# A change to a kernel

A Trainium2 kernel in raw Bass. Each change is traced through the code before it is run; then its result is given, and at the end why.

## The inputs

From the reference program:

~~~python
kernel_name = 'mk_recurrent_d2_jaxref_r8_f5a789'
~~~

The reference program's inputs, by name, type and shape:

~~~text
L0_attn_hidden_states: float32 [8, 1024, 128]
L0_attn_in_proj_w: float32 [512, 128]
L0_attn_conv_w: float32 [256, 4]
L0_attn_conv_b: float32 [256]
L0_attn_x_proj_w: float32 [96, 256]
L0_attn_dt_proj_w: float32 [256, 64]
L0_attn_dt_proj_b: float32 [256]
L0_attn_A_log: float32 [256, 16]
L0_attn_D: float32 [256]
L0_attn_out_proj_w: float32 [128, 256]
L0_ffn_expert_sel: float32 [16, 128]
L0_ffn_keys: float32 [16, 128, 32]
L0_ffn_values: float32 [16, 32, 128]
L0_ffn_route_scale: float32 [1]
L1_attn_W_left: float32 [256, 128]
L1_attn_conv_w: float32 [256, 1, 4]
L1_attn_conv_b: float32 [256]
L1_attn_W_delta: float32 [256, 256]
L1_attn_b_delta: float32 [256]
L1_attn_W_B: float32 [16, 256]
L1_attn_W_C: float32 [16, 256]
L1_attn_A_log: float32 [16]
L1_attn_W_right: float32 [256, 128]
L1_attn_ln_g: float32 [256]
L1_attn_ln_b: float32 [256]
L1_attn_W_out: float32 [128, 256]
L1_ffn_gate_w: float32 [8, 128]
L1_ffn_gate_b: float32 [8]
L1_ffn_expert_bias: float32 [8]
L1_ffn_w1: float32 [8, 128, 512]
L1_ffn_b1: float32 [8, 512]
L1_ffn_w2: float32 [8, 512, 128]
L1_ffn_b2: float32 [8, 128]
~~~

## The kernel

This version passes the check below. Parts that the changes do not touch are left out, as marked.

~~~python
from contextlib import ExitStack
import concourse.bass as bass
from concourse import mybir
ALU = mybir.AluOpType
ACT = mybir.ActivationFunctionType
AX = mybir.AxisListType
F32 = mybir.dt.float32
I32 = mybir.dt.int32
BF16 = mybir.dt.bfloat16
EXP_LN = "natural_log_exp_and_others"
P = 128
SEQS, LEN, DM = 8, 1024, 128
CH = 2
HALF = LEN // 2
TILES = LEN // P
NS = 16
UNITS = 2 * NS
TAPS = 4
RANK = 64
E0, K0, EH = 16, 4, 32
E1, FF = 8, 512
FB = FF // P
BLOCKS = LEN // P + E1 - 1
LAG = 2
AHEAD = 3
# ... lines 26 to 30 left out
def at_least(eng, sem, value):
    if isinstance(value, int) and value <= 0:
        return
    eng.wait_ge(sem, value)
def build(nc, T, out):
    ctx = ExitStack()
    with ctx:
        def sb(name, shape, dt=F32):
            return ctx.enter_context(nc.sbuf_tensor(name, shape, dt))
        def pb(name, n=512):
            return ctx.enter_context(nc.psum_tensor(name, [P, n], F32))
        def sem(name):
            return ctx.enter_context(nc.semaphore(name))
        x1_dram = T["x1"]
        ident = sb("ident", [P, P])
        part_rows = sb("part_rows", [96, 2 * NS])
        spread = sb("spread", [96, 2 * NS, P], BF16)
        in_w = sb("in_w", [P, 4 * P])
        conv_w = [sb(f"conv_w{l}", [P, CH, TAPS]) for l in range(2)]
        conv_b = [sb(f"conv_b{l}", [P, CH]) for l in range(2)]
        x_w = sb("x_w", [P, CH, RANK + 2 * NS])
        dt_w = sb("dt_w", [RANK, CH * P])
# ... lines 53 to 58 stand in the diff
        values = sb("values", [P, 4, DM])
        route = sb("route", [P, 1])
        delta_w = sb("delta_w", [P, CH, CH * P])
        side_w = sb("side_w", [P, 4 * P])
# ... lines 63 to 69 stand in the diff
        expert_bias = sb("expert_bias", [P, E1])
        before = sb("before", [P, P], BF16)
        ones = sb("ones", [P, P], BF16)
        tile_sizes = sb("tile_sizes", [P, E1, E1])
        tile_numbers = sb("tile_numbers", [P, BLOCKS, E1])
        idle = sb("idle", [P, 2])
        small = sb("small", [P, 4, 2 * NS])
        x_tok = sb("x_tok", [P, TILES, DM])
        x_back = sb("x_back", [P, TILES, DM])
        sum_tok = sb("sum_tok", [P, TILES, DM])
        g_tok = [sb(f"g_tok{q}", [P, TILES, DM]) for q in range(2)]
        stats = sb("stats", [P, TILES, 6])
        mv = sb("mv", [P, TILES, 2])
        rstd = sb("rstd", [P, TILES])
# ... lines 84 to 90 stand in the diff
        proj_rows = sb("proj_rows", [RANK + 2 * NS, LEN])
        parts = [sb(f"parts{q}", [96, LEN], BF16) for q in range(2)]
        rest = u[0:2 * NS, 0, :]
        mid = sb("mid", [2 * NS, LEN], BF16)
# ... lines 95 to 100 left out
        expert = [sb(f"expert{j}", [P, 2 * FF + FB + DM]) for j in range(2)]
# ... lines 102 to 107 left out
        block_y = [sb(f"block_y{j}", [P, DM]) for j in range(2)]
# ... lines 109 to 119 left out
        block_expert = [sb(f"block_expert{j}", [P, BLOCKS], I32) for j in range(2)]
        decay = [sb(f"decay{j}", [P, LEN]) for j in range(4)]
        hs = [sb(f"hs{j}", [P, LEN]) for j in range(2)]
        c_sb = [sb(f"c_sb{j}", [P, LEN]) for j in range(4)]
        weighted = [sb(f"weighted{j}", [P, LEN]) for j in range(4)]
        c_dram = [nc.dram_tensor(f"c_rows{q}", (NS, LEN), F32, kind="Internal").ap() for q in range(2)]
        sp_a = [x_tok[:, :, :].rearrange("p a b -> p (a b)"), xn[:, :, :].rearrange("p a b -> p (a b)")]
        sp_e = [conv_in[:, 0, TAPS:TAPS + LEN], sum_tok[:, :, :].rearrange("p a b -> p (a b)")]
        sp_t = conv_in[:, 1, TAPS:TAPS + LEN]
        one_col = hs[0][:, 0:CH * P].rearrange("p (c d) -> p c d", c=CH)
# ... lines 130 to 136 stand in the diff
        loaded = sem("loaded")
        prep = sem("prep")
        prep_act = sem("prep_act")
# ... lines 140 to 143 left out
        block_out = [sem(f"block_out{j}") for j in range(2)]
# ... lines 145 to 152 left out
        decay_ready = sem("decay_ready")
        inject_ready = sem("inject_ready")
        scanned = sem("scanned")
# ... lines 156 to 162 stand in the diff
        turned_stats = sem("turned_stats")
        ln_step = sem("ln_step")
        rstd_ready = sem("rstd_ready")
# ... lines 166 to 173 left out
        shifted, low_ready, log_ready, dt_ready = sem("shifted"), sem("low_ready"), sem("log_ready"), sem("dt_ready")
        u_ready, u_rest = sem("u_ready"), sem("u_rest")
        back_step1, back_done = sem("back_step1"), sem("back_done")
# ... lines 177 to 194 stand in the diff
            BLOCK += [(2 * i, f"T{i}", 0), (2 * i + 1, f"H{i}", 0), (2 * i + 2, f"Y{i}", 1)]
        def layer_at(seq):
            return None if seq < 0 or seq >= 2 * SEQS else int(seq >= SEQS)
        def uses(like):
            b, f = layer_at(like - 1), layer_at(like + 1)
            U = [(k, 0, n, j) for k, n, j in (BLOCK if layer_at(like) == 1 else [])] \
                + [(k, 1, n, j) for k, n, j in (BACK[b] if b is not None else [])] \
                + [(k, 2, n, j) for k, n, j in (FRONT[f] if f is not None else [])]
            return [(n, j) for k, _, n, j in sorted(U, key=lambda v: (v[0], v[1]))]
        BANKS = {like: [[n for n, b in uses(like) if b == j] for j in range(2)] for like in range(-1, 2 * SEQS + 1)}
# ... lines 205 to 210 left out
        def fill(pe, B, name):
            j, count = use(B, name)
            at_least(pe, free[j], count - 1)
            return side_ps[j], full[j]
        def taken(eng, B, name):
            j, count = use(B, name)
            eng.wait_ge(free[j], count)
        def take(eng, B, name):
            j, count = use(B, name)
            eng.wait_ge(full[j], count)
            return side_ps[j], free[j]
        def wait_apart(dve, sem, value):
            dve.wait_ge(sem, value)
            dve.tensor_copy(idle[:, 1:2], idle[:, 0:1])
# ... lines 225 to 251 left out
        def block_count(s, i):
            return PER_BODY[i % 2] * s + i // 2 + 1
# ... lines 254 to 261 left out
        def sp_blocks(sp, B, s, par, k):
            i = k // 2
            if k % 2 == 0 and 1 <= i <= BLOCKS:
                taken(sp, B, f"Y{i - 1}")
                sp.dma_start(T[f"sorted_y{par}"][(i - 1) * P:i * P, :], block_y[(i - 1) % 2][:, :])\
                    .then_inc(block_out[(i - 1) % 2], 16)
            if k % 2 == 0 and i + 1 < BLOCKS:
                sp_load_block(sp, B, s, par, i + 1)
        def pe_blocks(pe, B, s, k):
            i = k // 2
            if k % 2 == 0:
                if 1 <= i <= BLOCKS:
                    n = i - 1
                    taken(pe, B, f"H{n}")
# ... lines 276 to 283 stand in the diff
                    pe.transpose(bank[:, 0:P], block_x[i % 2][:, :], ident[:, :]).then_inc(done, 1)
            elif i < BLOCKS:
                pe.wait_ge(expert_in[i % 2], 16 * block_count(s, i))
                taken(pe, B, f"T{i}")
                bank, done = fill(pe, B, f"H{i}")
                for m in range(FB):
                    mm = pe.matmul(bank[:, m * P:(m + 1) * P], expert[i % 2][:, m * P:(m + 1) * P], block_xT[i % 2][:, :],
                                   start=True, stop=True)
# ... lines 292 to 317 stand in the diff
                s = front
                pool.wait_ge(experts_ready, s + 1)
                pool.wait_ge(zeroed, 16 * 2 * (BLOCKS - 1))
                for j in range(2):
                    at_least(pool, block_in[j], 16 * PER_BODY[j] * (s - 1))
            if back is not None and k == B_GATHER:
                for j in range(2):
                    pool.wait_ge(block_out[j], 16 * PER_BODY[j] * (back + 1))
        def pool_indirect(pool, front, back, par, k):
            if front is not None and S_SCATTER <= k < S_SCATTER + TILES // 2:
# ... lines 328 to 331 left out
            if back is not None and B_GATHER <= k < B_GATHER + TILES // 2:
                for n in range(2):
                    j = 2 * (k - B_GATHER) + n
                    pool.indirect_dma_start(g_tok[par][:, j, :], None, T[f"sorted_y{par}"],
                                            bass.IndirectOffsetOnAxis(slot_of[par][:, j:j + 1], 0)).then_inc(gathered, 16)
# ... lines 337 to 344 stand in the diff
            if k == S_PROJ[layer] + 1:
                r = RANK if layer == 0 else 0
                sp.wait_ge(rows_ready, 2 * g + 2)
                sp.dma_start(c_dram[q], proj_rows[r + NS:r + 2 * NS, :]).then_inc(c_stored, 16)
            if layer == 1 and k == UNITS - 1:
                sp_load_block(sp, B, s, q, 0)
        def pe_front(pe, B, layer, s, g, q, k):
            if k == S_TURN[layer]:
                pe.wait_ge(ln_step, 3 * g + 3)
                for n in range(2):
                    bank, done = fill(pe, B, f"tr{n}")
                    for j in range(4):
                        mm = pe.transpose(bank[:, j * P:(j + 1) * P], xn[:, 4 * n + j, :], ident[:, :])
                    mm.then_inc(done, 1)
            w = in_w if layer == 0 else side_w
            for c in range(CH):
                if k == S_X[layer][c]:
                    if c == 0:
                        taken(pe, B, "tr0")
                        taken(pe, B, "tr1")
                    for t in range(2):
                        bank, done = fill(pe, B, f"x{c}{t}")
                        pe.matmul(bank[:, :], w[:, c * P:(c + 1) * P], xnT[:, t * HALF:(t + 1) * HALF],
                                  start=True, stop=True).then_inc(done, 1)
            if k == S_LOGITS[layer]:
                bank, done = fill(pe, B, "logits")
                v, n = ((sel_w, E0), (gate_w, E1))[layer]
# ... lines 372 to 383 stand in the diff
                    bank, done = fill(pe, B, f"score{j}")
                    pe.matmul(bank[:, :], xnT[:, j * P:(j + 1) * P], keys[:, :], start=True, stop=True).then_inc(done, 1)
                if odd and j < TILES:
                    taken(pe, B, f"score{j}")
                    bank, done = fill(pe, B, f"turn{j}")
                    for m in range(4):
                        mm = pe.transpose(bank[:, m * P:(m + 1) * P], scored[j % 2][:, m * P:(m + 1) * P], ident[:, :])
                    mm.then_inc(done, 1)
                if not odd and 1 <= j <= TILES:
                    j -= 1
                    taken(pe, B, f"turn{j}")
                    bank, done = fill(pe, B, f"values{j}")
                    for m in range(4):
                        mm = pe.matmul(bank[:, 0:DM], scoredT[j % 2][:, m * P:(m + 1) * P],
                                       values[:, m, :], start=(m == 0), stop=(m == 3))
                    mm.then_inc(done, 1)
            if layer == 1 and k == S_RANKS:
# ... lines 401 to 408 left out
                for j in range(TILES):
                    mm = pe.matmul(bank[:, TILES * E1:(TILES + 1) * E1], ones[:, :], onehot[:, j, :],
                                   start=(j == 0), stop=(j == TILES - 1))
                mm.then_inc(done, 1)
            if k == S_PROJ[layer]:
                pe.wait_ge(silu_ready, g + 1)
                v, n = ((x_w, RANK + 2 * NS), (bc_w, 2 * NS))[layer]
                for t in range(2):
                    bank, done = fill(pe, B, f"proj{t}")
                    for c in range(CH):
                        mm = pe.matmul(bank[0:n, :], v[:, c, :], xl[q][:, c, t * HALF:(t + 1) * HALF],
                                       start=(c == 0), stop=(c == CH - 1))
                    mm.then_inc(done, 1)
            if k in (S_SP[layer], S_SP[layer] + 2):
# ... lines 423 to 425 left out
                for t in range(2):
                    bank, done = fill(pe, B, f"dt{c}{t}")
                    if layer == 0:
                        mm = pe.matmul(bank[:, :], dt_w[:, c * P:(c + 1) * P], proj_rows[0:RANK, t * HALF:(t + 1) * HALF],
                                       start=True, stop=True)
                    else:
                        for i in range(CH):
                            mm = pe.matmul(bank[:, :], delta_w[:, i, c * P:(c + 1) * P],
                                           xl[q][:, i, t * HALF:(t + 1) * HALF], start=(i == 0), stop=(i == CH - 1))
                    mm.then_inc(done, 1)
        def act_front(act, B, layer, s, g, q, k):
# ... lines 437 to 441 left out
            if k == S_TURN[layer]:
                for n in range(2):
                    bank, done = take(act, B, f"tr{n}")
                    act.activation(xnT[:, n * HALF:(n + 1) * HALF], bank[:, :], ACT.Copy).then_inc(done, 1)
            for c in range(CH):
                if k == S_X[layer][c]:
                    if c == 0:
                        at_least(act, conv_step, 8 * g)
                    for t in range(2):
                        bank, done = take(act, B, f"x{c}{t}")
                        act.activation(conv_in[:, c, TAPS - 1 + t * HALF:TAPS - 1 + (t + 1) * HALF], bank[:, :],
                                       ACT.Copy).then_inc(done, 1)
# ... lines 454 to 457 left out
            if layer == 0 and k >= S_FFN:
                j, odd = divmod(k - S_FFN, 2)
                if odd and j < TILES:
# ... lines 461 to 463 left out
                    act.activation(scoredT[j % 2], bank[:, :], ACT.Copy).then_inc(done, 1)
                if not odd and 1 <= j <= TILES:
# ... lines 466 to 469 left out
                    act.activation(g_tok[q][:, j, :], bank[:, 0:DM], ACT.Copy).then_inc(done, 1)
            if k == S_REST[layer] + 1:
                act.wait_ge(rest_ready, g + 1)
                act.activation(mid[:, :], rest, ACT.Copy).then_inc(mid_ready, 1)
                act.wait_ge(mid_ready, g + 1)
                act.activation(parts[q][2 * NS:4 * NS, :], mid[:, :], ACT.Copy).then_inc(mid_copied, 1)
            for c in range(CH):
                n = CH * g + c + 1
                if k == S_SP[layer] + 2 * c:
# ... lines 479 to 482 left out
                    for t in range(2):
                        cols = slice(t * HALF, (t + 1) * HALF)
                        bank, done = take(act, B, f"dt{c}{t}")
                        act.activation(sp_a[c][:, cols], bank[:, :], ACT.Abs, bias=dt_bs[layer][:, c:c + 1], scale=1 / GAMMA)
                        act.activation(dt[q][:, c, cols], bank[:, :], ACT.Relu, bias=dt_b[layer][:, c:c + 1]).then_inc(done, 1)
                if k == S_SP[layer] + 2 * c + 3:
                    act.wait_ge(shifted, n)
                    act.activation(sp_a[c], sp_t, ACT.Exp, scale=-GAMMA).then_inc(low_ready, 1)
            for c in range(CH):
                n = CH * g + c + 1
                if k == S_SP[layer] + 2 * c + 1:
                    taken(act, B, f"dt{c}0")
                    taken(act, B, f"dt{c}1")
                    act.activation(sp_e[c], sp_a[c], ACT.Exp, scale=-GAMMA).then_inc(abs_exp, 1)
                    act.wait_ge(abs_exp, n)
# ... lines 498 to 509 stand in the diff
                for c in range(CH):
                    i = act.activation(xl[q][:, c, :], xl[q][:, c, :], ACT.Silu, bias=conv_b[layer][:, c:c + 1])
                i.then_inc(silu_ready, 1)
                nc.scalar.preload_act_table_set(EXP_LN)
            if k == S_PROJ[layer]:
                r = RANK if layer == 0 else 0
                at_least(act, c_stored, 16 * g)
                at_least(act, b_ready, UNITS * (g - 1))
                for t in range(2):
                    cols = slice(t * HALF, (t + 1) * HALF)
                    bank, done = take(act, B, f"proj{t}")
                    act.activation(proj_rows[0:r + 2 * NS, cols], bank[0:r + 2 * NS, :], ACT.Copy).then_inc(rows_ready, 1)
                    act.activation(parts[q][0:2 * NS, cols], bank[r:r + 2 * NS, :], ACT.Copy).then_inc(done, 1)
        def dve_front(dve, B, layer, s, g, q, k):
            if k == S_STATS:
# ... lines 525 to 533 left out
                dve.tensor_scalar(rstd[:, :], mv[:, :, 1], EPS, None, ALU.add).then_inc(ln_step, 1)
# ... lines 535 to 542 left out
            if S_CONV[layer] <= k < S_CONV[layer] + 2 * TAPS:
# ... lines 544 to 546 left out
                if tap == 0:
# ... lines 548 to 553 left out
                    dve.tensor_scalar(xl[q][:, c, :], src, w, None, ALU.mult).then_inc(conv_step, 1)
                else:
                    dve.wait_ge(conv_step, 8 * g + TAPS * c + tap)
                    dve.scalar_tensor_tensor(xl[q][:, c, :], src, w, xl[q][:, c, :], ALU.mult,
                                             ALU.add).then_inc(conv_step, 1)
            if layer == 0 and k == S_GATE[0]:
                n = 9 * s
                taken(dve, B, "logits")
                dve.tensor_scalar(replaced[:, :, 0:E0], probs[:, :, 0:E0], 1.0, None, ALU.add).then_inc(gate_step0, 1)
# ... lines 563 to 570 left out
            if layer == 0 and k == S_GATE[0] + 1:
# ... lines 572 to 578 left out
                dve.scalar_tensor_tensor(share[:, :, :], replaced[:, :, 0:E0], 0.0, probs[:, :, 0:E0], ALU.is_lt,
                                         ALU.mult).then_inc(gate_step0, 1)
                dve.wait_ge(gate_step0, n + 6)
                dve.tensor_reduce(share_sum[:, :], share[:, :, :], AX.X, ALU.add).then_inc(gate_step0, 1)
# ... lines 583 to 587 left out
                dve.tensor_scalar(share_sum[:, :], share_sum[:, :], route[:, 0:1], None, ALU.mult).then_inc(gate_extra, 1)
                dve.wait_ge(gate_extra, 2 * s + 2)
                dve.tensor_tensor(share[:, :, :], share[:, :, :],
                                  share_sum[:, :].unsqueeze(2).to_broadcast([P, TILES, E0]), ALU.mult).then_inc(gate_step0, 1)
            if layer == 0 and S_FFN <= k < S_FFN + 2 * TILES and (k - S_FFN) % 2 == 0:
# ... lines 593 to 598 left out
                dve.scalar_tensor_tensor(scored[j % 2].rearrange("p (e h) -> p e h", h=EH),
                                         bank[:, :].rearrange("p (e h) -> p e h", h=EH), 0.0,
                                         share[:, j, :].unsqueeze(2).to_broadcast([P, E0, EH]),
                                         ALU.max, ALU.mult).then_inc(done, 1)
            if layer == 1 and k == S_GATE[1]:
# ... lines 604 to 606 left out
                dve.tensor_tensor(logits, bank[:, 0:TILES * E1].rearrange("p (j e) -> p j e", e=E1),
                                  gate_b[:, :].unsqueeze(1).to_broadcast([P, TILES, E1]), ALU.add).then_inc(done, 1)
                taken(dve, B, "logits")
                dve.tensor_tensor(logits, logits,
                                  expert_bias[:, :].unsqueeze(1).to_broadcast([P, TILES, E1]), ALU.add).then_inc(gate_step1, 1)
# ... lines 612 to 617 left out
            if layer == 1 and k == S_GATE[1] + 1:
# ... lines 619 to 621 left out
                    i = dve.match_replace(replaced[:, j, 0:2 * E1 - 1], wanted[:, j, 8:16], probs[:, j, E1:3 * E1 - 1],
                                          -SENTINEL)
                i.then_inc(gate_step1, 1)
# ... lines 625 to 636 stand in the diff
                n = 4 * s
                bank, _ = take(dve, B, "ranks")
# ... lines 639 to 641 left out
                dve.tensor_reduce(blocks_of[:, :], marks[:, 0:E1, :], AX.X, ALU.add).then_inc(slot_step, 1)
                dve.wait_ge(slot_step, n + 2)
                dve.tensor_tensor_scan(block_end[:, :], ones_e[:, :], blocks_of[:, :], 0.0, ALU.mult,
                                       ALU.add).then_inc(slot_step, 1)
# ... lines 646 to 649 left out
                dve.scalar_tensor_tensor(place[:, :, :], first_slot[:, :].unsqueeze(1).to_broadcast([P, TILES, E1]), float(P),
                                         bank[:, 0:TILES * E1].rearrange("p (j e) -> p j e", e=E1), ALU.mult,
                                         ALU.add).then_inc(done, 1)
                taken(dve, B, "ranks")
                dve.tensor_tensor(place[:, :, :], place[:, :, :], onehot[:, :, :], ALU.mult).then_inc(place_step, 1)
                dve.wait_ge(place_step, 2 * s + 1)
                dve.tensor_reduce(place_sum[:, :], place[:, :, :], AX.X, ALU.add).then_inc(place_step, 1)
# ... lines 657 to 659 left out
            if layer == 1 and k == S_RANKS + 1:
# ... lines 661 to 664 left out
                dve.tensor_reduce(expert_f[:, :], marks[:, :, :], AX.X, ALU.add).then_inc(expert_step, 1)
# ... lines 666 to 676 left out
            if k == S_REST[layer] + 2:
                dve.wait_ge(mid_ready, g + 1)
                dve.wait_ge(rest_ready, g + 1)
                dve.tensor_tensor(parts[q][4 * NS:6 * NS, :], rest, mid[:, :], ALU.subtract).then_inc(lo_ready, 1)
            if k == S_U[layer]:
                if layer == 1:
                    dve.wait_ge(clipped, CH * s + 1)
                else:
                    dve.wait_ge(dt_ready, CH * g + 1)
# ... lines 686 to 688 left out
                dve.tensor_tensor(u[:, 0, :], dt[q][:, 0, :], xl[q][:, 0, :], ALU.mult).then_inc(u_ready, 1)
# ... lines 690 to 697 left out
        def none(g, k):
            return isinstance(g, int) and (g < 0 or g >= 2 * SEQS)
        def count(g, k):
            return g * UNITS + (k + 1)
        def c_count(g, k):
            return 16 * (g * (UNITS // 4) + k // 4 + 1)
        def sp_core(sp, g, k, p, like):
            gc, kc = unit(g, k, -AHEAD)
            if not none(gc, kc) and not (like == -1 and k < UNITS - AHEAD):
                if kc == 0:
                    sp.wait_ge(c_stored, 16 * (gc + 1))
                at_least(sp, weighted_ready, count(gc, kc) - 4)
# ... lines 710 to 716 stand in the diff
                n = kb % NS
                if kb == 0:
                    pe.wait_ge(mid_copied, gb + 1)
                    pe.wait_ge(lo_ready, gb + 1)
                at_least(pe, scanned, count(gb, kb) - 2)
                for t in range(2):
                    cols = slice(t * HALF, (t + 1) * HALF)
                    mm = pe.matmul(b_ps[kb % 2][:, cols], spread[:, n, :], parts[side][:, cols], start=True, stop=True)
                mm.then_inc(b_ready, 1)
# ... lines 726 to 737 stand in the diff
            if not none(ga, ka) and not (like == -1 and k < UNITS - AHEAD):
                own = ka >= AHEAD
                layer = layer_at(like if own else like + 1)
                c, n = divmod(ka, NS)
                at_least(act, scanned, count(ga, ka) - 4)
                if n == 0:
                    if layer == 1:
                        act.wait_ge(clipped, CH * (ga - SEQS) + c + 1)
                    else:
                        act.wait_ge(dt_ready, CH * ga + c + 1)
                act.activation(decay[ka % 4][:, :], dt[p if own else 1 - p][:, c, :], ACT.Exp,
                               scale=A[layer][:, c, n:n + 1]).then_inc(decay_ready, 1)
        def dve_core(dve, g, k, p):
# ... lines 751 to 757 left out
            dve.wait_ge(b_ready, count(g, k))
            dve.tensor_tensor(b_ps[k % 2][:, :], u[:, c, :], b_ps[k % 2][:, :], ALU.mult).then_inc(inject_ready, 1)
            dve.wait_ge(decay_ready, count(g, k))
            at_least(dve, weighted_ready, count(g, k) - 2)
            dve.wait_ge(inject_ready, count(g, k))
            dve.tensor_tensor_scan(hs[k % 2][:, :], decay[k % 4][:, :], b_ps[k % 2][:, :], 0.0, ALU.mult, ALU.add)\
                .then_inc(scanned, 1)
        def pool_core(pool, g, k):
            pool.wait_ge(scanned, count(g, k))
            pool.wait_ge(c_in[k % 4], c_count(g, k))
            at_least(pool, summed, count(g, k) - 4)
            pool.tensor_tensor(weighted[k % 4][:, :], hs[k % 2][:, :], c_sb[k % 4][:, :], ALU.mult)\
                .then_inc(weighted_ready, 1)
        def pool_u(pool, g, p, layer):
            if layer == 1:
                pool.wait_ge(clipped, CH * (g - SEQS) + CH)
            else:
                pool.wait_ge(dt_ready, CH * g + CH)
            at_least(pool, scanned, count(g, -1))
            pool.tensor_tensor(u[:, 1, :], dt[p][:, 1, :], xl[p][:, 1, :], ALU.mult).then_inc(u_rest, 1)
        def pool_front(pool, layer, g, q, k):
            for c in range(CH):
# ... lines 780 to 801 stand in the diff
                        cols = slice((4 * n + j) * P, (4 * n + j + 1) * P)
                        for c in range(CH):
# ... lines 804 to 818 stand in the diff
                dve.wait_ge(g_ready, g + 1)
                for n in range(2):
                    tiles = slice(4 * n, 4 * n + 4)
# ... lines 822 to 859 stand in the diff
                taken(dve, B, "out1")
                dve.wait_ge(g_ready, g + 1)
                dve.tensor_tensor(sum_tok[:, :, :], sum_tok[:, :, :], g_tok[p][:, :, :], ALU.mult).then_inc(back_step1, 1)
        def pool_back(pool, B, layer, s, g, k):
            if k == (11, 18)[layer]:
                if layer == 0:
# ... lines 866 to 872 stand in the diff
            if k == S_Z[layer]:
                if layer == 1:
                    act.wait_ge(gathered, 16 * TILES * (s + 1))
# ... lines 876 to 883 stand in the diff
        def layer_of(g, static):
            return 0 if static < SEQS else 1
        def over_bodies(eng, body):
            body(-1, -1)
            body(0, 0)
            for layer in range(2):
                first = SEQS * layer + 1
                with eng.Fori(0, (SEQS - 2) // 2) as i:
# ... lines 892 to 900 left out
        def _(sp):
# ... lines 902 to 909 left out
            sp.dma_start(A[1][:, 0, :], T["A_log1"].rearrange("(a n) -> a n", a=1).to_broadcast([P, NS])).then_inc(loaded, 16)
# ... lines 911 to 930 left out
            sp.wait_ge(stored, 16 * (2 * SEQS + 2))
        @block.tensor
        def _(pe):
            pe.wait_ge(loaded, N_LOADS)
            pe.wait_ge(prep, PREP_ONES)
            for c in range(CH):
                mm = pe.matmul(side_ps[1][:, 0:DM], one_col[:, c, :], out_w[1][:, c, :], start=(c == 0), stop=(c == CH - 1))
            mm.then_inc(prep_pe, 1)
            pe.wait_ge(prep, PREP_GAIN)
            for c in range(CH):
                mm = pe.matmul(side_ps[1][:, DM:2 * DM], one_col[:, c, :], out_w[1][:, c, :], start=(c == 0), stop=(c == CH - 1))
            mm.then_inc(prep_pe, 1)
# ... lines 943 to 949 stand in the diff
                        pe_blocks(pe, (g, like), g - SEQS, k)
                    if like >= 1:
                        layer, s = local(g - 1, like - 1)
                        pe_back(pe, (g, like), layer, s, g - 1, (like - 1) % 2, k)
                    if like + 1 < 2 * SEQS:
# ... lines 955 to 958 left out
        def _(act):
# ... lines 960 to 964 left out
            act.activation(small[:, 0, 0:NS], A[1][:, 0, :], ACT.Abs).then_inc(prep_act, 1)
            act.wait_ge(prep_act, 2)
            act.activation(small[:, 1, 0:NS], small[:, 0, 0:NS], ACT.Exp, scale=-1.0).then_inc(prep_act, 1)
            act.wait_ge(prep_act, 3)
            act.activation(small[:, 3, 0:NS], small[:, 1, 0:NS], ACT.Copy, bias=1.0).then_inc(prep_act, 1)
            act.wait_ge(prep_act, 4)
            act.activation(small[:, 2, 0:NS], small[:, 3, 0:NS], ACT.Ln).then_inc(prep_act, 1)
            act.wait_ge(prep, PREP_ALL)
# ... lines 973 to 985 left out
        def _(dve):
            step = [0]
            def link(i):
                step[0] += 1
                i.then_inc(prep, 1)
                dve.wait_ge(prep, step[0])
            link(dve.memset(zeros[:, :], 0.0))
            dve.wait_ge(loaded, N_LOADS)
            link(dve.memset(one_col[:, :, :], 0.0))
            for c in range(CH):
                link(dve.tensor_scalar(one_col[:, c, :], one_col[:, c, :], ln_b[:, c:c + 1], None, ALU.add))
            assert step[0] == PREP_ONES
            dve.wait_ge(prep_pe, 1)
            for c in range(CH):
                link(dve.tensor_scalar(out_w[1][:, c, :], out_w[1][:, c, :], ln_g[:, c:c + 1], None, ALU.mult))
            link(dve.memset(one_col[:, :, :], 1.0))
# ... lines 1002 to 1008 stand in the diff
            link(dve.memset(idle[:, :], 0.0))
            link(dve.memset(probs[:, :, :], SENTINEL))
            link(dve.memset(wanted[:, :, :], SENTINEL))
            link(dve.memset(conv_in[:, :, 0:TAPS - 1], 0.0))
            link(dve.tensor_copy(spread[:, :, :], part_rows[:, :].unsqueeze(2).to_broadcast([96, 2 * NS, P])))
            dve.wait_ge(prep_act, 5)
            link(dve.tensor_scalar(A[0][:, :, :], A[0][:, :, :], -1.0, None, ALU.mult))
            link(dve.scalar_tensor_tensor(small[:, 3, 0:NS], small[:, 3, 0:NS], -1.0, small[:, 1, 0:NS], ALU.add,
                                          ALU.subtract))
            link(dve.tensor_tensor(small[:, 3, 0:NS], small[:, 2, 0:NS], small[:, 3, 0:NS], ALU.subtract))
            link(dve.scalar_tensor_tensor(small[:, 3, 0:NS], A[1][:, 0, :], 0.0, small[:, 3, 0:NS], ALU.max, ALU.add))
            for c in range(CH):
                link(dve.tensor_scalar(A[1][:, c, :], small[:, 3, 0:NS], -1.0, None, ALU.mult))
            assert step[0] == PREP_ALL, step[0]
            def body(g, like):
# ... lines 1024 to 1034 stand in the diff
                    if like == 2 * SEQS and k > LAST_BACK:
                        return
                    if like + 1 < 2 * SEQS:
# ... lines 1038 to 1041 left out
        def _(pool):
            def body(g, like):
                for k in range(UNITS):
# ... lines 1045 to 1049 left out
                    if layer_at(like - 1) is not None:
                        layer, s = local(g - 1, like - 1)
                        pool_back(pool, (g, like), layer, s, g - 1, k)
                    if 0 <= like < 2 * SEQS and k == 1:
                        pool_u(pool, g, like % 2, layer_at(like))
                    if like + 1 < 2 * SEQS:
                        layer, s = local(g + 1, like + 1)
                        pool_front(pool, layer, g + 1, (like + 1) % 2, k)
                    pool_indirect(pool, front, back, (like + 1) % 2, k)
            over_bodies(pool, body)
# ... lines 1060 to 1066 stand in the diff
    import concourse.bacc as bacc
    from concourse.bass_utils import run_bass_kernel_spmd
    w = {k: np.asarray(v) for k, v in inputs.items()}
    def halves(a):
        return a.reshape((CH, P) + a.shape[1:]).swapaxes(0, 1)
    data = {
        "x": w["L0_attn_hidden_states"].reshape(SEQS * LEN, DM),
        "ident": np.eye(P, dtype=np.float32),
        "part_rows": np.tile(np.eye(2 * NS, dtype=np.float32), (3, 1)),
# ... lines 1076 to 1124 left out
~~~

## The check

Each version is built for the chip and then run in the instruction-level simulator with its race detector on. The run must end, and the outputs must be finite and agree with the reference within bounds. A version can fail by a data race, a semaphore race, a deadlock, NaN or inf, wrong values, a read of memory that it has not written, or a refusal by the build. The simulator fills memory that was never written with NaN and refuses most reads of bytes that still belong to an earlier tile. The race detector takes semaphore waits and drains, with what follows from them, as order. Queue order serves between TensorE's matmuls and transposes, except in the row-tile case below; on another engine it does not order a compute instruction's write after an earlier compute instruction's read, whatever the distance. It also counts as data races, when nothing orders them, two engines on one PSUM bank and 32-partition quadrant, reads included; two matmuls from different row tiles of one tiling mode into one bank and quadrant; and two Pool instructions in which different Q7 cores both read or both write the same 16 partitions, the cores being counted from each operand's start partition. A wait on an engine's compute instruction covers its earlier compute instructions. Most reads of SBUF or PSUM bytes last written under another tensor's name are refused, padding included.

## Change 1, to the kernel above

~~~diff
--- before.py
+++ after.py
@@ -53,6 +53,8 @@
         dt_b = [sb(f"dt_b{l}", [P, CH]) for l in range(2)]
         A = [sb(f"A{l}", [P, CH, NS]) for l in range(2)]
         skip_d = sb("skip_d", [P, CH])
+        diag_d = sb("diag_d", [P, CH, P])
+        ones_row = sb("ones_row", [1, P])
         out_w = [sb(f"out_w{l}", [P, CH, DM]) for l in range(2)]
         sel_w = sb("sel_w", [P, E0])
         keys = sb("keys", [P, E0 * EH])
@@ -63,7 +65,6 @@
         bc_w = sb("bc_w", [P, CH, 2 * NS])
         ln_g = sb("ln_g", [P, CH])
         ln_b = sb("ln_b", [P, CH])
-        gain_sum = sb("gain_sum", [P, DM])
         bias_out = sb("bias_out", [P, DM])
         gate_w = sb("gate_w", [P, E1])
         gate_b = sb("gate_b", [P, E1])
@@ -84,7 +85,7 @@
         xnT = sb("xnT", [P, LEN])
         conv_in = sb("conv_in", [P, CH, LEN + TAPS])
         xl = [sb(f"xl{q}", [P, CH, LEN]) for q in range(2)]
-        zs = [sb(f"zs{q}", [P, CH, LEN]) for q in range(2)]
+        zs = [sb(f"zs{q}", [P, TILES, CH * P]) for q in range(2)]
         dt = [sb(f"dt{q}", [P, CH, LEN]) for q in range(2)]
         u = sb("u", [P, CH, LEN])
         xn = sb("xn", [P, TILES, DM])
@@ -130,7 +131,6 @@
         out_stats = sb("out_stats", [P, TILES, 6])
         out_mv = sb("out_mv", [P, TILES, 2])
         out_r = sb("out_r", [P, TILES])
-        out_nm = sb("out_nm", [P, TILES])
         b_ps = [pb(f"b_ps{j}", LEN) for j in range(2)]
         y_ps = pb("y_ps", LEN)
         side_ps = [pb(f"side_ps{j}") for j in range(2)]
@@ -156,7 +156,6 @@
         weighted_ready = sem("weighted_ready")
         summed = sem("summed")
         y_taken = sem("y_taken")
-        evac = sem("evac")
         full = [sem(f"side_full{j}") for j in range(2)]
         free = [sem(f"side_free{j}") for j in range(2)]
         back_sum = sem("back_sum")
@@ -177,18 +176,18 @@
         back_act = sem("back_act")
         FRONT = [
             [(4, "tr0", 0), (4, "tr1", 1), (5, "x00", 0), (5, "x01", 1), (6, "x10", 0), (6, "x11", 1), (6, "logits", 0),
-             (7, "z00", 0), (7, "z01", 1), (7, "z10", 0), (7, "z11", 1)]
+             (7, "z0", 0), (7, "z1", 1), (7, "z2", 0), (7, "z3", 1)]
             + [(10 + 2 * j, f"score{j}", 0) for j in range(TILES)] + [(11 + 2 * j, f"turn{j}", 1) for j in range(TILES)]
             + [(12 + 2 * j, f"values{j}", 1) for j in range(TILES)]
             + [(19, "proj0", 0), (19, "proj1", 1)]
             + [(21, "dt00", 0), (21, "dt01", 1), (23, "dt10", 0), (23, "dt11", 1)],
             [(7, "tr0", 1), (7, "tr1", 0), (9, "x00", 1), (9, "x01", 0), (9, "logits", 1), (12, "x10", 0), (12, "x11", 0),
-             (13, "ranks", 1), (15, "z00", 1), (15, "z01", 0), (15, "z10", 1), (15, "z11", 0),
+             (13, "ranks", 1), (15, "z0", 1), (15, "z1", 0), (15, "z2", 1), (15, "z3", 0),
              (21, "proj0", 1), (21, "proj1", 0), (23, "dt00", 1), (23, "dt01", 0), (25, "dt10", 1), (25, "dt11", 0)],
         ]
         BACK = [
-            [(9, "out0", 0), (9, "out1", 1)],
-            [(3, "turned0", 1), (3, "turned1", 0), (5, "turned2", 1), (5, "turned3", 0), (11, "out0", 1), (11, "out1", 0)],
+            [(3, "yT0", 0), (3, "yT1", 1), (3, "yT2", 0), (3, "yT3", 1), (8, "out0", 0), (8, "out1", 1)],
+            [(3, "yT0", 1), (3, "yT1", 0), (3, "yT2", 1), (3, "yT3", 0), (5, "out0", 1), (5, "out1", 0)],
         ]
         BLOCK = []
         for i in range(BLOCKS):
@@ -276,8 +275,9 @@
                     bank, done = fill(pe, B, f"Y{n}")
                     for m in range(FB):
                         mm = pe.matmul(bank[:, 0:DM], hidden[n % 2][:, m * P:(m + 1) * P],
-                                       expert[n % 2][:, FF + m * DM:FF + (m + 1) * DM], start=(m == 0), stop=(m == FB - 1))
-                    mm.then_inc(done, 1)
+                                       expert[n % 2][:, FF + m * DM:FF + (m + 1) * DM], start=(m == 0), stop=False)
+                    pe.matmul(bank[:, 0:DM], ones_row[:, :], expert[n % 2][0:1, 2 * FF + FB:2 * FF + FB + DM],
+                              start=False, stop=True).then_inc(done, 1)
                 if i < BLOCKS:
                     pe.wait_ge(block_in[i % 2], 16 * block_count(s, i))
                     bank, done = fill(pe, B, f"T{i}")
@@ -292,26 +292,22 @@
                 mm.then_inc(done, 1)
         def act_blocks(act, B, s, k):
             i = k // 2
+            if k % 2 == 0 and 1 <= i <= BLOCKS:
+                n = i - 1
+                at_least(act, block_out[n % 2], 16 * (block_count(s, n) - 1))
+                bank, done = take(act, B, f"Y{n}")
+                act.activation(block_y[n % 2][:, :], bank[:, 0:DM], ACT.Copy).then_inc(done, 1)
             if i >= BLOCKS:
                 return
             if k % 2 == 0:
                 bank, done = take(act, B, f"T{i}")
                 act.activation(block_xT[i % 2][:, :], bank[:, 0:P], ACT.Copy).then_inc(done, 1)
             else:
-                if i >= 2:
-                    take(act, B, f"Y{i - 2}")
                 bank, done = take(act, B, f"H{i}")
                 for m in range(FB):
                     a = act.activation(hidden[i % 2][:, m * P:(m + 1) * P], bank[:, m * P:(m + 1) * P], ACT.Relu,
                                        bias=expert[i % 2][:, 2 * FF + m:2 * FF + m + 1])
                 a.then_inc(done, 1)
-        def dve_blocks(dve, B, s, k):
-            i = k // 2 - 1
-            if k % 2 == 0 and 0 <= i < BLOCKS:
-                at_least(dve, block_out[i % 2], 16 * (block_count(s, i) - 1))
-                bank, done = take(dve, B, f"Y{i}")
-                dve.tensor_tensor(block_y[i % 2][:, :], bank[:, 0:DM], expert[i % 2][:, 2 * FF + FB:2 * FF + FB + DM],
-                                  ALU.add).then_inc(done, 1)
         S_SCATTER, B_GATHER = 16, 1
         def pool_waits(pool, front, back, k):
             if front is not None and k == S_SCATTER:
@@ -337,8 +333,8 @@
         S_LOAD, S_STATS, S_RSTD, S_NORM, S_TURN = 0, 1, 2, 3, (4, 7)
         S_CONV, S_X, S_LOGITS = (9, 12), ((5, 6), (9, 12)), (6, 9)
         S_GATE = (7, 9)
-        S_Z, S_SILU, S_PROJ, S_REST, S_SP, S_U = (7, 15), (18, 20), (19, 21), (20, 22), (21, 23), (27, 29)
-        S_FFN, S_RANKS, S_OUT = 10, 13, (9, 11)
+        S_Z, S_SILU, S_PROJ, S_REST, S_SP, S_U = (7, 15), (18, 20), (19, 21), (20, 22), (21, 23), (28, 30)
+        S_FFN, S_RANKS, S_OUT, S_YT = 10, 13, (8, 5), 3
         def sp_front(sp, B, layer, s, g, q, k):
             if k == S_LOAD:
                 sp_load_x(sp, layer, s, g)
@@ -372,12 +368,13 @@
                 for j in range(TILES):
                     mm = pe.matmul(bank[:, n * j:n * j + n], xnT[:, j * P:(j + 1) * P], v[:, :], start=True, stop=True)
                 mm.then_inc(done, 1)
-            for c in range(CH):
-                for t in range(2):
-                    if k == S_Z[layer]:
-                        bank, done = fill(pe, B, f"z{c}{t}")
-                        pe.matmul(bank[:, :], w[:, (CH + c) * P:(CH + c + 1) * P], xnT[:, t * HALF:(t + 1) * HALF],
-                                  start=True, stop=True).then_inc(done, 1)
+            if k == S_Z[layer]:
+                for b in range(TILES // 2):
+                    bank, done = fill(pe, B, f"z{b}")
+                    for j in range(2):
+                        mm = pe.matmul(bank[:, j * CH * P:(j + 1) * CH * P], xnT[:, (2 * b + j) * P:(2 * b + j + 1) * P],
+                                       w[:, CH * P:2 * CH * P], start=True, stop=True)
+                    mm.then_inc(done, 1)
             if layer == 0 and k >= S_FFN:
                 j, odd = divmod(k - S_FFN, 2)
                 if not odd and j < TILES:
@@ -498,12 +495,10 @@
                     act.activation(sp_t, sp_e[c], ACT.Ln, bias=1.0, scale=KAPPA).then_inc(low_ln, 1)
                     act.activation(sp_e[c], sp_e[c], ACT.Ln, bias=1.0).then_inc(high_ln, 1)
             if k == S_Z[layer]:
-                if layer == 0:
-                    at_least(act, evac, 2 * (g - 1))
-                for c in range(CH):
-                    for t in range(2):
-                        bank, done = take(act, B, f"z{c}{t}")
-                        act.activation(zs[q][:, c, t * HALF:(t + 1) * HALF], bank[:, :], ACT.Silu).then_inc(done, 1)
+                for b in range(TILES // 2):
+                    bank, done = take(act, B, f"z{b}")
+                    act.activation(zs[q][:, 2 * b:2 * b + 2, :], bank[:, :].rearrange("p (j d) -> p j d", j=2), ACT.Silu)\
+                        .then_inc(done, 1)
                 nc.scalar.preload_act_table_set(EXP_LN)
             if k == S_SILU[layer]:
                 act.wait_ge(conv_step, 8 * g + 8)
@@ -625,12 +620,12 @@
                 dve.wait_ge(gate_step1, n + 4)
                 dve.tensor_scalar(onehot[:, :, :], replaced[:, :, 0:E1], -SENTINEL, None, ALU.is_le).then_inc(gate_step1, 1)
             for c in range(CH):
-                if k == S_SP[layer] + 2 * c + 3:
+                if k == S_SP[layer] + 2 * c + 4:
                     dve.wait_ge(high_ln, CH * g + c + 1)
                     dve.wait_ge(low_ready, CH * g + c + 1)
                     dve.scalar_tensor_tensor(sp_e[c], sp_e[c], -LN_ERROR, sp_a[c], ALU.add, ALU.max).then_inc(log_ready, 1)
             for c in range(CH):
-                if layer == 1 and k == S_SP[1] + 2 * c + 5:
+                if layer == 1 and k == S_SP[1] + 2 * c + 6:
                     dve.wait_ge(dt_ready, CH * g + c + 1)
                     dve.tensor_scalar(dt[q][:, c, :], dt[q][:, c, :], 1e-4, 10.0, ALU.max, ALU.min).then_inc(clipped, 1)
             if layer == 1 and k == S_RANKS:
@@ -710,7 +705,7 @@
                 side = p if kc >= AHEAD else 1 - p
                 n = kc % NS
                 sp.dma_start(c_sb[kc % 4][:, :], c_dram[side][n:n + 1, :].to_broadcast([P, LEN])).then_inc(c_in[kc % 4], 16)
-        def pe_core(pe, g, k, p):
+        def pe_core(pe, g, k, p, like):
             gb, kb = unit(g, k, -1)
             if not none(gb, kb):
                 side = p if kb else 1 - p
@@ -726,12 +721,19 @@
             gr, kr = unit(g, k, LAG)
             if not none(gr, kr):
                 c, n = divmod(kr, NS)
-                pe.wait_ge(weighted_ready, count(gr, kr))
+                layer = layer_at(like if k >= LAG else like - 1)
+                own = p if k >= LAG else 1 - p
                 if n == 0:
                     at_least(pe, y_taken, gr * 2 + c)
-                for t in range(2):
-                    cols = slice(t * HALF, (t + 1) * HALF)
-                    mm = pe.matmul(y_ps[:, cols], ident[:, :], weighted[kr % 4][:, cols], start=(n == 0), stop=(n == NS - 1))
+                    for j in range(TILES if layer == 0 else 0):
+                        cols = slice(j * P, (j + 1) * P)
+                        pe.matmul(y_ps[:, cols], xl[own][:, c, cols], diag_d[:, c, :], start=(j % 4 == 0), stop=False,
+                                  skip_group_check=True)
+                pe.wait_ge(weighted_ready, count(gr, kr))
+                for j in range(TILES):
+                    cols = slice(j * P, (j + 1) * P)
+                    mm = pe.matmul(y_ps[:, cols], weighted[kr % 4][:, cols], ident[:, :], is_transpose=True,
+                                   start=(layer == 1 and n == 0 and j % 4 == 0), stop=(n == NS - 1), skip_group_check=True)
                 mm.then_inc(summed, 1)
         def act_core(act, g, k, p, like):
             ga, ka = unit(g, k, -AHEAD)
@@ -780,22 +782,18 @@
                 if k == S_SP[layer] + 2 * c + 2:
                     pool.wait_ge(low_ln, CH * g + c + 1)
                     pool.tensor_tensor(sp_t, sp_t, sp_a[c], ALU.add).then_inc(shifted, 1)
-                if k == S_SP[layer] + 2 * c + 4:
+                if k == S_SP[layer] + 2 * c + 5:
                     pool.wait_ge(log_ready, CH * g + c + 1)
                     pool.tensor_tensor(dt[q][:, c, :], dt[q][:, c, :], sp_e[c], ALU.add).then_inc(dt_ready, 1)
-        def dve_take_y(dve, g, c, p, layer):
+        def dve_take_y(dve, g, c, p):
             dve.wait_ge(summed, count(g, c * NS + NS - 1))
-            if layer == 0:
-                dve.scalar_tensor_tensor(xl[p][:, c, :], xl[p][:, c, :], skip_d[:, c:c + 1], y_ps[:, :],
-                                         ALU.mult, ALU.add).then_inc(y_taken, 1)
-                dve.wait_ge(y_taken, 2 * g + c + 1)
-                dve.tensor_tensor(xl[p][:, c, :], xl[p][:, c, :], zs[p][:, c, :], ALU.mult).then_inc(evac, 1)
-            else:
-                dve.tensor_tensor(xl[p][:, c, :], zs[p][:, c, :], y_ps[:, :], ALU.mult).then_inc(y_taken, 1)
+            d = slice(c * P, (c + 1) * P)
+            dve.tensor_tensor(zs[p][:, :, d], zs[p][:, :, d], y_ps[:, :].rearrange("p (j d) -> p j d", d=P), ALU.mult)\
+                .then_inc(y_taken, 1)
         def pe_back(pe, B, layer, s, g, p, k):
             if k == S_OUT[layer]:
-                if layer == 0:
-                    pe.wait_ge(evac, 2 * g + 2)
+                for n in (2, 3):
+                    taken(pe, B, f"yT{n}")
                 for n in range(2):
                     bank, done = fill(pe, B, f"out{n}")
                     for j in range(4):
@@ -804,15 +802,13 @@
                             mm = pe.matmul(bank[:, j * DM:(j + 1) * DM], xl[p][:, c, cols], out_w[layer][:, c, :],
                                            start=(c == 0), stop=(c == CH - 1))
                     mm.then_inc(done, 1)
-            if layer == 1 and k in (3, 5):
-                if k == 3:
-                    pe.wait_ge(y_taken, 2 * g + 2)
-                for n in (0, 1) if k == 3 else (2, 3):
-                    bank, done = fill(pe, B, f"turned{n}")
-                    for j in range(2):
-                        for c in range(CH):
-                            mm = pe.transpose(bank[:, (2 * j + c) * P:(2 * j + c + 1) * P],
-                                              xl[p][:, c, (2 * n + j) * P:(2 * n + j + 1) * P], ident[:, :])
+            if k == S_YT:
+                pe.wait_ge(y_taken, 2 * g + 2)
+                for n in range(4):
+                    c, t = divmod(n, 2)
+                    bank, done = fill(pe, B, f"yT{n}")
+                    for j in range(4):
+                        mm = pe.transpose(bank[:, j * P:(j + 1) * P], zs[p][:, 4 * t + j, c * P:(c + 1) * P], ident[:, :])
                     mm.then_inc(done, 1)
         def dve_back(dve, B, layer, s, g, p, k):
             if layer == 0 and k == S_OUT[0]:
@@ -822,38 +818,26 @@
                     bank, done = take(dve, B, f"out{n}")
                     dve.tensor_tensor(sum_tok[:, tiles, :], bank[:, :].rearrange("p (j d) -> p j d", d=DM),
                                       g_tok[p][:, tiles, :], ALU.mult).then_inc(done, 1)
-            if layer == 1 and k in (3, 5):
-                for n in (0, 1) if k == 3 else (2, 3):
-                    bank, done = take(dve, B, f"turned{n}")
-                    for j in range(2):
-                        i = dve.bn_stats(out_stats[:, 2 * n + j, :], bank[:, 2 * j * P:2 * (j + 1) * P])
-                    i.then_inc(done, 1)
-            if layer == 1 and k == 5:
-                for n in (2, 3):
-                    taken(dve, B, f"turned{n}")
-                dve.tensor_copy(idle[:, 1:2], idle[:, 0:1])
+            if layer == 1 and k == 2:
+                dve.wait_ge(y_taken, 2 * g + 2)
+                for j in range(TILES):
+                    i = dve.bn_stats(out_stats[:, j, :], zs[p][:, j, :])
+                i.then_inc(back_sum, 1)
+                wait_apart(dve, back_sum, s + 1)
                 for j in range(TILES):
                     i = dve.bn_aggr(out_mv[:, j, :], out_stats[:, j, :])
                 i.then_inc(back_step1, 1)
-                dve.wait_ge(back_step1, 4 * s + 1)
+                dve.wait_ge(back_step1, 3 * s + 1)
                 dve.tensor_scalar(out_r[:, :], out_mv[:, :, 1], EPS, None, ALU.add).then_inc(back_step1, 1)
-            if layer == 1 and k == 8:
-                dve.wait_ge(back_act, 2 * s + 2)
-                dve.scalar_tensor_tensor(out_nm[:, :], out_mv[:, :, 0], -1.0, out_r[:, :], ALU.mult, ALU.mult)\
-                    .then_inc(back_step1, 1)
-                dve.wait_ge(back_step1, 4 * s + 3)
-                for j in range(TILES):
-                    i = dve.scalar_tensor_tensor(sum_tok[:, j, :], gain_sum[:, :], out_nm[:, j:j + 1], bias_out[:, :],
-                                                 ALU.mult, ALU.add)
-                i.then_inc(back_sum, 1)
             for n in range(2 if layer == 1 and k == S_OUT[1] else 0):
                 if n == 0:
-                    dve.wait_ge(back_sum, s + 1)
+                    dve.wait_ge(back_act, 2 * s + 2)
+                    at_least(dve, dt_ready, CH * (g + 2))
                 bank, done = take(dve, B, f"out{n}")
                 for j in range(4):
                     m = 4 * n + j
                     i = dve.scalar_tensor_tensor(sum_tok[:, m, :], bank[:, j * DM:(j + 1) * DM],
-                                                 out_r[:, m:m + 1], sum_tok[:, m, :], ALU.mult, ALU.add)
+                                                 out_r[:, m:m + 1], bias_out[:, :], ALU.mult, ALU.add)
                 i.then_inc(done, 1)
             if layer == 1 and k == 17:
                 taken(dve, B, "out0")
@@ -866,7 +850,7 @@
                     taken(pool, B, "out0")
                     taken(pool, B, "out1")
                 else:
-                    pool.wait_ge(back_step1, 4 * s + 4)
+                    pool.wait_ge(back_step1, 3 * s + 3)
                 pool.wait_ge(x_back_in, 16 * (g + 1))
                 pool.tensor_tensor(x_back[:, :, :], x_back[:, :, :], sum_tok[:, :, :], ALU.add).then_inc(back_done, 1)
         def act_back(act, B, layer, s, g, p, k):
@@ -876,8 +860,13 @@
                 act.activation(g_tok[p][:, :, :], g_tok[p][:, :, :], ACT.Silu).then_inc(g_ready, 1)
                 if layer_at(B[1] + 1) != layer:
                     nc.scalar.preload_act_table_set(EXP_LN)
-            if layer == 1 and k == 7:
-                act.wait_ge(back_step1, 4 * s + 2)
+            if k == S_YT:
+                for n in range(4):
+                    c, t = divmod(n, 2)
+                    bank, done = take(act, B, f"yT{n}")
+                    act.activation(xl[p][:, c, t * HALF:(t + 1) * HALF], bank[:, :], ACT.Copy).then_inc(done, 1)
+            if layer == 1 and k == S_YT:
+                act.wait_ge(back_step1, 3 * s + 2)
                 act.activation(out_r[:, :], out_r[:, :], ACT.Ln).then_inc(back_act, 1)
                 act.wait_ge(back_act, 2 * s + 1)
                 act.activation(out_r[:, :], out_r[:, :], ACT.Exp, scale=-0.5).then_inc(back_act, 1)
@@ -943,7 +932,7 @@
             pe.wait_ge(prep, PREP_ALL)
             def body(g, like):
                 for k in range(UNITS):
-                    pe_core(pe, g, k, like % 2)
+                    pe_core(pe, g, k, like % 2, like)
                     if like == 2 * SEQS and k > LAST_BACK:
                         return
                     if layer_at(like) == 1:
@@ -1002,7 +991,12 @@
             assert step[0] == PREP_GAIN
             dve.wait_ge(prep_pe, 2)
             link(dve.tensor_copy(bias_out[:, :], side_ps[1][:, 0:DM]))
-            link(dve.tensor_copy(gain_sum[:, :], side_ps[1][:, DM:2 * DM]))
+            for c in range(CH):
+                link(dve.scalar_tensor_tensor(out_w[1][:, c, :], side_ps[1][:, DM:2 * DM], -1.0 / (CH * P), out_w[1][:, c, :],
+                                              ALU.mult, ALU.add))
+            for c in range(CH):
+                link(dve.tensor_scalar(diag_d[:, c, :], ident[:, :], skip_d[:, c:c + 1], None, ALU.mult))
+            link(dve.memset(ones_row[:, :], 1.0))
             for l in range(2):
                 link(dve.tensor_scalar(dt_bs[l][:, :], dt_b[l][:, :], 1 / GAMMA, None, ALU.mult))
             link(dve.memset(ones_e[:, :], 1.0))
@@ -1024,11 +1018,9 @@
                 for k in range(UNITS):
                     dve_core(dve, g, k, like % 2)
                     if like >= 1 and k == LAG - 1:
-                        dve_take_y(dve, g - 1, 1, (like - 1) % 2, int(like - 1 >= SEQS))
+                        dve_take_y(dve, g - 1, 1, (like - 1) % 2)
                     if 0 <= like < 2 * SEQS and k == NS + LAG - 1:
-                        dve_take_y(dve, g, 0, like % 2, int(like >= SEQS))
-                    if layer_at(like) == 1:
-                        dve_blocks(dve, (g, like), g - SEQS, k)
+                        dve_take_y(dve, g, 0, like % 2)
                     if like >= 1:
                         layer, s = local(g - 1, like - 1)
                         dve_back(dve, (g, like), layer, s, g - 1, (like - 1) % 2, k)
@@ -1060,7 +1052,7 @@
 PREP_ZERO = 1
 PREP_ONES = PREP_ZERO + 1 + CH
 PREP_GAIN = PREP_ONES + CH + 1
-PREP_ALL = PREP_GAIN + 10 + 4 + CH
+PREP_ALL = PREP_GAIN + 14 + 4 + CH
 def kernel(**inputs):
     import ml_dtypes
     import numpy as np
~~~

### Trace

1. Hunks in order.
   - Buffers: `diag_d` [128,2,128] and `ones_row` [1,128] are added. `gain_sum`, `out_nm` and `evac` go. `zs` becomes token-major [P,8,256].
   - FRONT/BACK tables: z0..z3; yT0..yT3 at k=3 in both layers; out at 8 and 5.
   - Blocks: the Y bias becomes a K=1 matmul, and the Y evacuation moves from VectorE to ScalarE.
   - Front: z is computed token-major. log, dt, clip and u each move one k later.
   - `pe_core`: accumulating fp32 transposes into `y_ps`, with a diagonal matmul for the layer 0 skip.
   - `dve_take_y` writes `zs`. `pe_back`/`act_back` turn `zs` back into `xl`.
   - `dve_back`: statistics at k=2, no mean term. `out_w[1]` is centred in prep. PREP_ALL is +4.

2. Prep count. One link is removed (`gain_sum`); added are 2 (`out_w[1]`), 2 (`diag_d`) and 1 (`ones_row`). Net +4, and 10 becomes 14. PE waits `PREP_ALL` before its bodies, so `diag_d` and `ones_row` are written before their first read. `out_w[1]` is rewritten after `dve.wait_ge(prep_pe, 2)`, so both PE reads are over. Arithmetic: W' = W - colsum/256, so y·W' = y·W - mean·colsum. With `out_r` and `bias_out` this equals the old formula.

3. `y_ps` flags, layer 0. Eight column groups of 128 fill two banks. Diagonal matmuls j=0 and j=4 have start and clear each bank's bits; j=1..3 and 5..7 find clear bits and overwrite. All 16 rounds of transposes then have start=False and should add. Layer 1: at n=0, j=0 and 4 clear, the others overwrite; n=1..15 add. Does a transpose accumulate? The Trainium skill's PSUM page says that 1- and 2-byte transposes never accumulate; it reports that an fp32 one sets the written bit, and gives no exception for its adding. `weighted` and `ident` are F32. Nothing printed contradicts accumulation, but some risk stays.

4. Operand sense. lhsT=`weighted[..cols]` [channels,128 tokens] with `ident` gives [token, channel]. The diagonal one gives xl[d,tok]*skip[d] at [tok,d]. `dve_take_y` views `y_ps` as (j d) against `zs[p][:, :, d]`: the same shape [128,8,128], with one PSUM input.

5. `own` and `layer` in `pe_core`. n==0 occurs at k=2 and k=18, both ≥ LAG, so `own=p` and the layer is that of `like`. At like=-1 and like=16, `none` skips the rest. `xl[own]` was finished by ScalarE's Silu, for which PE waited `silu_ready` at S_PROJ one body earlier.

6. Bank reuse of `y_ps`. At k=2 PE waits `y_taken` ≥ 2g, supplied by VectorE at k=1; at k=18 it waits 2g+1, supplied at k=17. VectorE at k=17 waits `summed` for unit 15, which PE issues at position 17 after `b_ready` of unit 18. No cycle.

7. `zs` life. The write at S_Z (k=7 or 15) follows ScalarE's takes of yT0..3 at k=3, which wait for PE's reads; PE itself waited `y_taken`. `bn_stats` readers are covered in layer 1 by `act.wait_ge(back_step1, 3*s+2)`. The lost `evac` wait is thus replaced. VectorE's read in take_y follows `decay_ready` waits on ScalarE instructions behind the Silu.

8. `xl` life. ScalarE writes `xl[p]` in k=3 after PE's y_taken wait, hence after the scans that used u and after the diagonal reads. PE's out waits `taken` yT2 (bank 0 in layer 0) and yT3 (bank 1). Next conv into the same `xl` starts at k=9 or 12. VectorE has taken out0/out1 at k=8 or 5, which closes PE's reads.

9. Side bank order. k=3 needs yT0, yT1, then yT2 on yT0's bank: `fill` waits for the previous free, given by ScalarE at k=3 in the same order. In layer 1, H1 comes before yT on both engines. At k=5, H2 (bank 0), out0 (bank 1), out1 (bank 0) agree with blocks before back. Layer 0 out at 8 follows front's z at 7 on PE, or tr at 7 when the front is layer 1.

10. Blocks. ScalarE takes Y{n} at k=2n+2 and then T{n+1}; PE fills Y{n} and then T{n+1}. The removed `take(Y{i-2})` guarded `hidden`: for H{i} at 2i+1, Y{i-2} was taken at 2i-2. `block_y` reuse waits `block_out` with the old count. Expert reload follows SP's `taken` Y, after PE's bias read. The bias was the same on every partition, since it was added per token, so row 0 suffices.

11. K=1 matmul after K=128 ones in one bank: is this across row tiles? Both start at row 0. The stated conflict is between different row tiles of one tiling mode, and only one start is used here. ones_row at [0:1] and the expert row at partition 0 are matched.

12. `dve_back` layer 1. `back_sum` goes up once per s, and `wait_apart` separates `bn_aggr`. `back_step1` gains aggr, add, and the k=17 product: 3 per s, matching 3s+1, 3s+2, 3s+3. `out_mv` rewrite is after `back_act` 2s+2; `out_r` rewrite is after `taken` at k=17.

13. `sum_tok` is sp_e[1]. Layer 1 now writes it at k=5; `at_least(dve, dt_ready, CH*(g+2))` with g the back sequence equals all counts through the current body's sequence. That closes it. Layer 0 at k=8 is behind `weighted_ready`, whose Pool instructions follow the add. `g_ready` at k=7 precedes k=8.

14. Delayed softplus, layer 1: log 27/29, dt 28/30, clip 29/31, u 30. ScalarE at position 29 waits the first clip, which needs VectorE's unit 29 with decay issued at 26. `low_ready` of c=1 comes from ScalarE position 28. No ring. Layer 0: log 25/27, dt 26/28, u 28 waits dt c=0.

15. Space grows by 1024+512-512-32 = 992 bytes per partition. The total stands partly in omitted lines and cannot be formed; the kernel is large, so a refusal is possible but not shown.

16. Weighing: no certain fault was found. The riskiest new access is the accumulating transpose into `y_ps`, supported by F32 operands and one start per bank. The riskiest reuse is `zs`, closed by ScalarE's yT takes. The forecast is a pass, with wrong values or a space refusal as the remaining risks.

Verdict before the run: it passes the check (chance of passing: 75 in 100).

### Result

The version deadlocked.

~~~text
DeadlockException: Deadlock detected!
simulate(): machine quiescent with 5 timeline(s) still parked — deadlock:
  The program has branches, so an instruction said to be still to come may never run.
  Core 0: DVE is stuck at I-15042 (EventSemaphore, just before kernel.py:839): dt_ready (Sem156) is 32 and must be >= 34. Everything found on this core that adds to it has run; PL I-16741 (TensorTensor, kernel.py:787) is the last in program order.
  Core 0: SP is stuck at I-2145 (DMACopy, kernel.py:249): back_done (Sem160) is 15 and must be >= 16. PL I-16938 (TensorTensor, kernel.py:855) would add 1, but comes 1 instruction after I-16937, where PL is stuck.
  Core 0: ACT is stuck at I-16945 (EventSemaphore, just after kernel.py:862): barrier_Pool_Activation_PE_DVE_SP_release (Sem97) is 0 and must be >= 1. PL I-16954 (EventSemaphore) would add 4, but comes 5 instructions after I-16937, where PL is stuck.
  Core 0: PE is stuck at I-16947 (EventSemaphore, just after kernel.py:802): barrier_Pool_Activation_PE_DVE_SP_release (Sem97) is 0 and must be >= 1. PL I-16954 (EventSemaphore) would add 4, but comes 5 instructions after I-16937, where PL is stuck.
  Core 0: PL is stuck at I-16937 (EventSemaphore, just before kernel.py:855): back_step1 (Sem159) is 23 and must be >= 24. DVE I-15055 (TensorTensor, kernel.py:846) would add 1, but comes 10 instructions after I-15042, where DVE is stuck.
~~~

## Trying a fix

VectorE is stuck at `dt_ready` 32, waiting for 34. `at_least(dve, dt_ready, CH * (g + 2))`, new in `dve_back`, names the back sequence's `g`. In the closing body `like` is 16 and that `g` is 15, so it asks 2 * 17 = 34. Only 16 sequences exist, each adding `CH` = 2, and Pool has added all 32. Pool's `back_step1` wait (23 of 24), SP's `back_done` wait (15 of 16) and the PE and ScalarE barrier waits follow from it. The repair must drop the wait only where the body has no sequence of its own. Removing it everywhere would uncover the `sum_tok` write against `sp_e[1]`, the same bytes. No other printed wait added by the change counts a front past the last sequence.

~~~diff
--- before.py
+++ after.py
@@ -833,5 +833,6 @@
                 if n == 0:
                     dve.wait_ge(back_act, 2 * s + 2)
-                    at_least(dve, dt_ready, CH * (g + 2))
+                    if layer_at(B[1]) is not None:
+                        at_least(dve, dt_ready, CH * (g + 2))
                 bank, done = take(dve, B, f"out{n}")
                 for j in range(4):
~~~

At `like` 16 `layer_at` gives None, so 34 is never asked. Body 15 already waited for 32. Pool's `sum_tok` read at k=18 of body 15 precedes its later `weighted_ready` increments, on which VectorE waited in that body, so the closing write stays ordered. All other bodies are unchanged, and the run had reached the last one. What remains is a hidden fault in values, chiefly the accumulating transposes into `y_ps`, or a race reported later. Chance of passing: 85 in 100.

The patched version passed the check.

The run confirms that body 16 must not ask for the wait; the patched version was not run on a chip. The fault is cured and no part of the change is given up. The try's "would uncover the `sum_tok` write" is false: the clip at k=31 of the previous body already waits for `CH * g + c + 1`, the same count, so the kept wait adds no order. Its "must drop the wait only where the body has no sequence of its own" falls with it: dropping the wait in every body would lose no order either. The run did not test removing it.

## Why change 1 failed

A wait may ask only for increments that the whole run makes. `dt_ready` rises once per `c` in `pool_front`, which runs only under `if like + 1 < 2 * SEQS`, so body 16 can reach no higher count than body 15.

Before the change, layer 1's `sum_tok` write at k == 8 had no such wait: where the body has a sequence of its own, VectorE's clip of that sequence had already waited for its last `dt_ready` increment one body earlier.

A chip would hang as well (not run). The code's count decides this, and the Trainium skill's page on debugging hangs names unsatisfiable semaphore waits as a cause.

The trace in hindsight. Step 13 went wrong. It quoted `at_least(dve, dt_ready, CH*(g+2))`, said that it "equals all counts through the current body's sequence", and closed there. For bodies 8 < `like` ≤ 15 that holds. The trip through body 16 was not run, although step 5 had already noted that `none` skips the rest at like=16.

Three printed places give the answer: `dve_back` is called with `g - 1` under `if like >= 1`, `if like == 2 * SEQS and k > LAST_BACK` shows a body 16, and `if like + 1 < 2 * SEQS` bars the front from it. `at_least` offers no escape, since it drops only values ≤ 0.

The step could also have seen that the wait was not needed. Step 14 puts the layer 1 clips at 29 and 31, and each waits for `dt_ready` before VectorE enters the next body.

Step 16's "no certain fault was found" follows from the omission. Its worry over the accumulating transpose comes from step 3 and has no part in this deadlock. The patched version passes with those transposes in place, which settles them for the simulator only.

To carry over. When a software-pipelined body gains a wait on a count raised by a neighbouring stage, compute the value in the last body, where that stage no longer runs, and compare it with the total number of increments.
